# A change to a kernel

A Trainium2 kernel in raw Bass. Each change is traced through the code before it is run; then its result is given, and at the end why.

## The inputs

From the reference program:

~~~python
kernel_name = 'mk_macaron_d1_jaxref_r4_01ad4f'
~~~

The reference program's inputs, by name, type and shape:

~~~text
L0_attn_hidden_states: float32 [2, 2048, 256]
L0_attn_Wq: float32 [512, 256]
L0_attn_bq: float32 [512]
L0_attn_Wk: float32 [512, 256]
L0_attn_bk: float32 [512]
L0_attn_Wv: float32 [512, 256]
L0_attn_bv: float32 [512]
L0_attn_Wo: float32 [256, 512]
L0_attn_bo: float32 [256]
L0_ffn_w_gate: float32 [704, 256]
L0_ffn_w_up: float32 [704, 256]
L0_ffn_w_down: float32 [256, 704]
~~~

## The kernel

This version passes the check below. Parts that the changes do not touch are left out, as marked.

~~~python
from contextlib import ExitStack
import numpy as np
import concourse.bass as bass
from concourse import mybir
F32 = mybir.dt.float32
F32R = mybir.dt.float32r
ALU = mybir.AluOpType
ACT = mybir.ActivationFunctionType
AX_X = mybir.AxisListType.X
P = 128
BLOCK = 16
SIX = 6.0
# ... lines 13 to 18 left out
def macaron_kernel(nc, x_in, wq, bq, wk, bk, wv, bv, wo, bo, w_gate, w_up, w_down, out):
    T, D = x_in.shape
    I = w_gate.shape[0]
    E = wq.shape[0]
    B = 2
    S = T // B
    NT = T // P
    NS = S // P
    KD = D // P
    KE = E // P
    G = 2 * I
    GT = G // P
# ... lines 31 to 33 left out
    HK = I // P
    HR = I - HK * P
# ... lines 36 to 46 left out
    assert HR == 64 and G == GT * P and GT * D == 4 * I and E == 4 * P and NS == 16
    ctx = ExitStack()
    with ctx:
        def sb(name, shape, dt=F32, at=ctx):
            return at.enter_context(nc.sbuf_tensor(name, shape, dt))
        def ps(name, shape):
            return ctx.enter_context(nc.psum_tensor(name, shape, F32))
        def sem(name):
            return ctx.enter_context(nc.semaphore(name))
        x = sb("x", [P, NT, D])
        ident = sb("ident", [P, P])
        w1_hi = sb("w1_hi", [P, KD, G], F32R)
        w1_lo = sb("w1_lo", [P, KD, G], F32R)
        wd_hl = sb("wd_hl", [P, HK + 1, 2 * D], F32R)
# ... lines 61 to 92 left out
        T_hi = sb("T_hi", [P, 2, HK + 1 + KD, P], F32R, at=ffn)
        T_lo = sb("T_lo", [P, 2, HK + KD, P], F32R, at=ffn)
# ... lines 95 to 121 left out
        xn = sb("xn", [P, 4, D], at=att)
        plain = ExitStack()
        xk = sb("xk", [P, NS, D], at=plain)
        s_buf = sb("s_buf", [P, 2, NS, QT * P], at=plain)
        plain.close()
        p_hi = sb("p_hi", [P, NS, QT * P], F32R, at=att)
        p_lo = sb("p_lo", [P, 2, NS, QT * P], F32R, at=att)
        v_hl = sb("v_hl", [P, NS, VW], F32R, at=att)
        m2 = sb("m2", [P, QT], at=att)
        shift = sb("shift", [P, QT], at=att)
        rinv = sb("rinv", [P, QT], at=att)
        ctx.enter_context(att)
        bank5 = ps("bank5", [P, 5, 512])
        bank2 = ps("bank2", [P, 2, 512])
        bank_b = ps("bank_b", [P, 512])
        bank4 = bank5[:, 0:4, :]
        bank_a = bank5[:, 4, :]
        value_banks = (bank_a, bank_b[:])
        top_bank = bank2[:, 0, :]
        shift_bank = bank2[:, 1, 0:QT * P]
        flat5 = bank5[:].rearrange("p a n -> p (a n)")
        gu = flat5[:, 0:G]
        yabs = flat5[:, 3 * 512:3 * 512 + Z]
        dn = bank_b[:, 0:D]
        dn_last = bank4[:, 1, 0:D]
        wabs = (flat5[:, 3 * 512:3 * 512 + I], bank2[:].rearrange("p a n -> p (a n)")[:, 0:I])
        m_bank = bank4[:, 2, :]
        woT_bank = (bank_b[:], bank2[:, 0, :])
        nv_bank = bank_b[:]
        rk_sum, bv_sum = bank4[:, 2, 0:D], bank4[:, 2, D:2 * D]
        bq_sum = bank2[:, 0, 0:1 + KD]
        ident_set, ident_done, half_set, neg_set = (sem("ident_set"), sem("ident_done"), sem("half_set"),
                                                    sem("neg_set"))
        gate_in, up_in, wd_in = sem("gate_in"), sem("up_in"), sem("wd_in")
        qk_in, wv_in, wo_in, b_in = sem("qk_in"), sem("wv_in"), sem("wo_in"), sem("b_in")
        x_parts = ((0, 4), (4, 8), (8, 16), (16, 24), (24, 32))
        x_in_s = [sem(f"x_in{n}") for n in range(len(x_parts))]
        wc = {k: sem("w_" + k) for k in ("amax", "up", "neg", "inv", "y", "abs", "rnd", "grid", "q", "T", "hi",
                                         "sub", "lo")}
        aw = {k: sem("aw_" + k) for k in ("bcast", "woT", "woT_s", "m", "m_hi", "m_sub", "m_lo", "nv", "nv_hi",
                                          "nv_sub", "nv_lo", "bq", "bq_s", "rows", "rows_s", "bias")}
        x_tot, x_nm, x_var, x_eps = sem("x_tot"), sem("x_nm"), sem("x_var"), sem("x_eps")
        stat_set, mv_done, g_stats, g_rstd, g_nmr = (sem("stat_set"), sem("mv_done"), sem("g_stats"),
                                                     sem("g_rstd"), sem("g_nmr"))
# ... lines 166 to 171 stand in the diff
        T_done, hi_done, sub_done, lo_done = sem("T_done"), sem("hi_done"), sem("sub_done"), sem("lo_done")
        first_lo, late_lo = sem("first_lo"), sem("late_lo")
        dn_done, down_done, x_new, x_last = sem("dn_done"), sem("down_done"), sem("x_new"), sem("x_last")
        o_eps, o_rstd, o_nmr = sem("o_eps"), sem("o_rstd"), sem("o_nmr")
        xk_done, xk2_done, kT_done, khi_done, klo_done = (sem("xk_done"), sem("xk2_done"), sem("kT_done"),
                                                          sem("khi_done"), sem("klo_done"))
        r_done, r_std, rb_done = sem("r_done"), sem("r_std"), sem("rb_done")
        v_done, vhi_done, vlo_done, ones_set = sem("v_done"), sem("vhi_done"), sem("vlo_done"), sem("ones_set")
        q_done, qhi_done, qlo_done, xb_done = sem("q_done"), sem("qhi_done"), sem("qlo_done"), sem("xb_done")
        s_done, evac_done, top_done, topT_done, m_done = (sem("s_done"), sem("evac_done"), sem("top_done"),
                                                          sem("topT_done"), sem("m_done"))
        sh_done, spread_done, diff_done, exp_done = (sem("sh_done"), sem("spread_done"), sem("diff_done"),
                                                    sem("exp_done"))
        phi_done, plo_done, pv_done, ri_done, x_att = (sem("phi_done"), sem("plo_done"), sem("pv_done"),
                                                       sem("ri_done"), sem("x_att"))
        stored = sem("stored")
        sixths = sem("sixths")
        block = ctx.enter_context(nc.Block())
        def blocks(ap):
            return ap.rearrange("p (b k) -> p b k", k=BLOCK)
        def spread(ap, n):
            return ap.unsqueeze(2).to_broadcast([P, n, BLOCK])
        def ffn_rounds(step, first):
            for c in range(first, NT + 2):
                step(c, c % 2)
        def hidden(k):
            return between(k, 0, NT - 1)
        def ahead(k):
            return between(k, -LEAD, NT - LEAD - 1)
        def chain(k):
            return between(k, -LEAD, NT - 1)
        def number(f, k):
            return NCH * f + k + LEAD + 1
        def number_lo(f, k):
            return (NCH - 2) * f + k + LEAD + 1
        def late(k):
            return k >= NT - 2
        def T_bank(k):
            return bank5[:, 0:2, :] if k == NT - 2 else bank2[:]
        def early(k):
            return isinstance(k, int) and k < 0
        def yabs_of(k, lo, hi):
            return yabs_x[:] if early(k) else yabs[:, lo:hi]
        def keys_bank(b, g):
# ... lines 216 to 236 left out
        def part(c):
            return 0 if hidden(c) else I, Z if ahead(c) else I
        def weight_groups():
            for j in range(0, GT, 4):
                tiles = range(j, min(j + 4, GT))
                cols = slice(j * P, (tiles[-1] + 1) * P)
                for kd in range(KD):
                    yield ([wraw[:, t * D + kd * P:t * D + (kd + 1) * P] for t in tiles],
                           w1_hi[:, kd, cols], w1_lo[:, kd, cols], -(-(tiles[-1] + 1) * D // I))
            for k in range(0, HK + 1, 2):
                yield ([wraw[:, GT * D + dh * I + q * P:GT * D + dh * I + (q + 1) * P] if q < HK else wst[:, dh, :]
                        for q in (k, k + 1) for dh in range(KD)],
                       wd_hl[:, k:k + 2, 0:D], wd_hl[:, k:k + 2, D:], NW)
# ... lines 250 to 258 left out
        def _(sp):
# ... lines 260 to 275 left out
            for n, b in enumerate((bq, bk, bv)):
# ... lines 277 to 293 left out
        def _(pool):
# ... lines 295 to 337 left out
            def weight_q(i):
# ... lines 339 to 343 left out
                if i >= 4:
                    for half in range(2):
                        last = nc.gpsimd.tensor_tensor(
                            out=blocks(wst[:, i - 4, half * HR:(half + 1) * HR]),
                            in0=blocks(wgrid[:, i % 2, HK * P:I]),
                            in1=spread(wsm[:, 2, i * HB + HK * P // BLOCK:(i + 1) * HB], HR // BLOCK), op=ALU.mult)
# ... lines 350 to 359 left out
            def ffn_step(f):
# ... lines 361 to 370 left out
                def quantised(k, par):
# ... lines 372 to 377 left out
                    if hidden(k):
                        pieces += [(0, I, 0), (I - HR, I, I)]
                    for lo, hi, to in pieces:
                        nb = (hi - lo) // BLOCK
                        last = nc.gpsimd.tensor_tensor(out=blocks(zq[:, to:to + hi - lo]), in0=blocks(grid[:, lo:hi]),
                                                       in1=spread(s_neg[:, par, lo // BLOCK:hi // BLOCK], nb),
                                                       op=ALU.mult)
                    last.then_inc(zq_done, 1)
                def step(c, par):
                    if hidden(c - 1) and c < NT:
                        residual(c - 1, 1 - par)
                    if hidden(c + 2) and ahead(c + 2):
# ... lines 390 to 463 left out
        def _(dve):
# ... lines 465 to 483 left out
                c = slice(first * HB, last * HB)
                nc.vector.tensor_reduce(out=wsm[:, 0, c], in_=blocks(wraw[:, first * I:last * I]), axis=AX_X,
                                        op=ALU.max, apply_absolute_value=True).then_inc(wc["amax"], 1)
                dve.wait_ge(wc["amax"], n)
                nc.vector.tensor_scalar(out=wsm[:, 1, c], in0=wsm[:, 0, c], scalar1=TINY * SIX, scalar2=INV_SIX_UP,
                                        op0=ALU.max, op1=ALU.mult).then_inc(wc["up"], 1)
                nc.vector.tensor_scalar(out=wsm[:, 2, c], in0=wsm[:, 0, c], scalar1=TINY * SIX, scalar2=-1.0 / SIX,
                                        op0=ALU.max, op1=ALU.mult).then_inc(wc["neg"], 1)
                dve.wait_ge(wc["up"], n)
                nc.vector.reciprocal(wsm[:, 3, c], wsm[:, 1, c]).then_inc(wc["inv"], 1)
                dve.wait_ge(wc["inv"], n)
            def weight_y(i):
                if i >= 2:
                    dve.wait_ge(wc["abs"], i - 1)
                    dve.wait_ge(wc["rnd"], i - 1)
                nc.vector.tensor_tensor(out=blocks(wy[:, i % 2, :]), in0=blocks(wraw[:, i * I:(i + 1) * I]),
                                        in1=spread(wsm[:, 3, i * HB:(i + 1) * HB], HB),
                                        op=ALU.mult).then_inc(wc["y"], 1)
            def weight_grid(i):
                wabs_i = wabs[i % 2 if i < 4 else 0]
                dve.wait_ge(wc["y"], i + 1)
                dve.wait_ge(wc["abs"], i + 1)
                if i:
                    dve.wait_ge(wc["grid"], i)
                nc.vector.scalar_tensor_tensor(out=wrnd[:], in0=wabs_i, scalar=ROUND, in1=wy[:, i % 2, :],
                                               op0=ALU.max, op1=ALU.add).then_inc(wc["rnd"], 1)
                dve.wait_ge(wc["rnd"], i + 1)
                if i >= 2:
                    dve.wait_ge(wc["q"], i - 1)
                nc.vector.scalar_tensor_tensor(out=wgrid[:, i % 2, :], in0=wabs_i, scalar=ROUND, in1=wrnd[:],
                                               op0=ALU.max, op1=ALU.subtract).then_inc(wc["grid"], 1)
            def row_term(t):
                if t:
                    dve.wait_ge(r_done, t)
                nc.vector.scalar_tensor_tensor(out=st_junk[:, 1, :], in0=x[:, t, :], scalar=nmean[:, t:t + 1],
                                               in1=rk_row[:], op0=ALU.add, op1=ALU.mult,
                                               accum_out=r_all[:, t:t + 1]).then_inc(r_done, 1)
            def row_terms_whole(b):
                t = slice(b * NS, (b + 1) * NS)
                dve.wait_ge(r_done, (b + 1) * NS)
                nc.vector.tensor_tensor(out=r_all[:, t], in0=r_all[:, t], in1=rstd[:, t],
                                        op=ALU.mult).then_inc(r_std, 1)
                dve.wait_ge(r_std, b + 1)
                nc.vector.tensor_scalar(out=r_all[:, t], in0=r_all[:, t], scalar1=r0[:], scalar2=None,
                                        op0=ALU.add).then_inc(rb_done, 1)
# ... lines 529 to 534 stand in the diff
                    lo, hi = part(k)
                    n = slice(lo // BLOCK, hi // BLOCK)
                    if hi == Z:
                        dve.wait_ge(xn_done, NT * f + k + LEAD + 1)
                    if lo == 0:
                        dve.wait_ge(gu_read, NT * f + k + 1)
                    nc.vector.tensor_reduce(out=amax[:, n], in_=blocks(z[:, lo:hi]), axis=AX_X, op=ALU.max,
                                            apply_absolute_value=True).then_inc(amax_done, 1)
                    dve.wait_ge(amax_done, number(f, k))
                    nc.vector.scalar_tensor_tensor(out=s_up[:, n], in0=amax[:, n], scalar=TINY * SIX,
                                                   in1=c_up[:, n], op0=ALU.max, op1=ALU.mult).then_inc(up_done, 1)
                    if f or between(k, 2 - LEAD, NT - 1):
                        dve.wait_ge(zq_done, number(f, k) - 2)
                    nc.vector.scalar_tensor_tensor(out=s_neg[:, par, n], in0=amax[:, n], scalar=TINY * SIX,
                                                   in1=c_neg[:, n], op0=ALU.max, op1=ALU.mult)
                    dve.wait_ge(up_done, number(f, k))
                    if between(k, 1, NT - 1) and ahead(k - 1):
                        dve.wait_ge(yx_done, NT * f + k + LEAD)
                    nc.vector.reciprocal(s_inv[:, n], s_up[:, n]).then_inc(inv_done, 1)
                def to_grid(k):
                    lo, hi = part(k)
                    if lo == 0:
                        dve.wait_ge(y_done, NT * f + k + 1)
                    if hi == Z:
                        dve.wait_ge(yx_done, NT * f + k + LEAD + 1)
                    dve.wait_ge(abs_done, number(f, k))
                    nc.vector.scalar_tensor_tensor(out=rounded[:, lo:hi], in0=yabs_of(k, lo, hi), scalar=ROUND,
                                                   in1=y[:, lo:hi], op0=ALU.max,
                                                   op1=ALU.add).then_inc(rnd_done, 1)
                    dve.wait_ge(rnd_done, number(f, k))
                    if f or between(k, 1 - LEAD, NT - 1):
                        dve.wait_ge(zq_done, number(f, k) - 1)
                    nc.vector.scalar_tensor_tensor(out=grid[:, lo:hi], in0=yabs_of(k, lo, hi), scalar=ROUND,
                                                   in1=rounded[:, lo:hi], op0=ALU.max,
                                                   op1=ALU.subtract).then_inc(grid_done, 1)
                def scaled(k):
                    lo, hi = part(k)
                    dve.wait_ge(inv_done, number(f, k))
                    if lo == I:
                        nc.vector.tensor_tensor(out=blocks(y[:, I:Z]), in0=blocks(z[:, I:Z]),
                                                in1=spread(s_inv[:, HB:ZB], D // BLOCK),
                                                op=ALU.mult).then_inc(yx_done, 1)
                    else:
                        nc.vector.tensor_tensor(out=blocks(y[:, 0:I]), in0=blocks(z[:, 0:I]),
# ... lines 579 to 581 left out
                def blocks_of(c, par):
# ... lines 583 to 588 left out
                    if f and hidden(c) and not late(c):
# ... lines 590 to 601 left out
                def lower_first(k, par):
                    dve.wait_ge(hi_done, number(f, k))
                    nc.vector.tensor_tensor(out=T_lo[:, par, 0:4, :],
                                            in0=bank2[:, 0, :].rearrange("p (n t) -> p n t", t=P),
                                            in1=T_hi[:, par, 0:4, :].bitcast(F32),
                                            op=ALU.subtract).then_inc(first_lo, 1)
                def lower_late(k, par):
                    bank = T_bank(k).rearrange("p a (n t) -> p (a n) t", t=P)
                    dve.wait_ge(hi_done, number(f, k))
                    nc.vector.tensor_tensor(out=T_lo[:, par, 0:HK, :], in0=bank[:, 0:HK, :],
                                            in1=T_hi[:, par, 0:HK, :].bitcast(F32), op=ALU.subtract)
                    nc.vector.tensor_tensor(out=T_hi[HR:P, par, HK + KD, :], in0=bank[HR:P, HK + KD, :],
                                            in1=T_hi[HR:P, par, HK + KD, :].bitcast(F32),
# ... lines 615 to 623 left out
                def residual_last():
                    dve.wait_ge(dn_done, NT * (f + 1))
                    nc.vector.scalar_tensor_tensor(out=x[:, NT - 1, :], in0=dn_last, scalar=0.5, in1=x[:, NT - 1, :],
                                                   op0=ALU.mult, op1=ALU.add).then_inc(x_last, 1)
                def step(c, par):
# ... lines 629 to 631 left out
                    if hidden(c + 3):
# ... lines 633 to 819 left out
        def _(act):
            act.wait_ge(ident_done, 1)
            nc.scalar.activation(neg_ident[:], ident[:], ACT.Copy, scale=-1.0).then_inc(neg_set, 1)
            def upper_group(n):
                _, hi_dst, lo_dst, _ = groups[n]
                act.wait_ge(wc["T"], n + 1)
                nc.scalar.activation(hi_dst, group_bank(n, hi_dst), ACT.Copy).then_inc(wc["hi"], 1)
            def lower_group(n):
                _, hi_dst, lo_dst, _ = groups[n]
                act.wait_ge(wc["sub"], n + 1)
                nc.scalar.activation(lo_dst, group_bank(n, hi_dst), ACT.Copy).then_inc(wc["lo"], 1)
# ... lines 831 to 895 left out
                minus_mean(t, n)
                variance_of(t, n)
            def keys_upper(b, g):
                act.wait_ge(kT_done, b * NG + (g + 1))
                if b:
                    act.wait_ge(s_done, CH * HQ)
                nc.scalar.activation(k_hi[:, :, g * 512:(g + 1) * 512], keys_bank(b, g),
                                     ACT.Copy).then_inc(khi_done, 1)
            def keys_normalised(t):
                act.wait_ge(o_nmr, t // 4 + 1)
                nc.scalar.activation(keys_input(0, t // 4, t % 4), x[:, t, :], ACT.Identity, scale=rstd[:, t:t + 1],
                                     bias=nmr[:, t:t + 1]).then_inc(xk_done, 1)
            def new_statistics(n):
                act.wait_ge(x_att, QT * (n + 1))
                for t in range(QT * n, QT * (n + 1)):
                    statistics(t, NT + t)
            def ffn_step(f):
                def absolute(k):
                    lo, hi = part(k)
                    if lo == 0:
                        act.wait_ge(y_done, NT * f + k + 1)
                    if hi == Z:
                        act.wait_ge(yx_done, NT * f + k + LEAD + 1)
                    if f or between(k, 1 - LEAD, NT - 1):
                        act.wait_ge(grid_done, number(f, k) - 1)
                    nc.scalar.activation(yabs_of(k, lo, hi), y[:, lo:hi], ACT.Abs, scale=ROUND).then_inc(abs_done, 1)
                def down_out(t, par):
                    act.wait_ge(dn_done, NT * f + t + 1)
                    if f or between(t, 2, NT - 1):
                        act.wait_ge(x_new, (NT - 1) * f + t - 1)
                    nc.scalar.activation(down[:, par, :], dn, ACT.Copy, scale=0.5).then_inc(down_done, 1)
                def bank_of(k):
                    return T_bank(k).rearrange("p a (n t) -> p (a n) t", t=P)
                def chain_upper(k, par):
                    bank = bank_of(k)
                    t = slice(0, HK + 1 + KD) if hidden(k) else slice(HK, HK + KD)
                    act.wait_ge(T_done, number(f, k))
                    nc.scalar.activation(T_hi[:, par, t, :], bank[:, t, :], ACT.Copy).then_inc(hi_done, 1)
                def chain_rest(k, par):
                    bank = bank_of(k)
                    t = slice(4 if f else 0, HK + KD) if hidden(k) else slice(HK, HK + KD)
                    act.wait_ge(sub_done, number_lo(f, k))
                    last = nc.scalar.activation(T_lo[:, par, t, :], bank[:, t, :], ACT.Copy)
                    if hidden(k):
# ... lines 940 to 946 stand in the diff
                def normalise(t):
                    if f:
                        act.wait_ge(nmr_done, t // QT + 1)
                    else:
                        act.wait_ge(g_nmr, t // 4 + 1)
                    if f or between(t, 1, NT - 1):
                        act.wait_ge(yx_done, NT * f + t)
                    nc.scalar.activation(z[:, I:Z], x[:, t, :], ACT.Identity, scale=rstd[:, bass.ds(t, 1)],
                                         bias=nmr[:, bass.ds(t, 1)]).then_inc(xn_done, 1)
                def step(c, par):
                    measured = f == 0 and 0 <= c - 2 < NT - 2
                    extra = f == 0
                    if chain(c + 1):
                        absolute(c + 1)
                    if late(c) and chain(c):
                        chain_upper(c, par)
                    if extra and c == NT - 1:
                        keys_upper(0, 0)
                    if hidden(c - 1) and c < NT:
                        down_out(c - 1, 1 - par)
                    if measured:
                        act.wait_ge(x_new, c - 1)
                        mean_of(c - 2, c - 2)
                    if c < 0:
                        silu_gate(c + 3)
                    if extra and c == 0:
                        upper_group(G1 + 2)
                    if chain(c) and not late(c):
                        chain_upper(c, par)
                    if extra and c == -1:
                        upper_group(G1)
                    if extra and c == 0:
# ... lines 979 to 984 stand in the diff
                        nv_upper()
                    if extra and c == -1:
                        upper_group(G1 + 1)
                        lower_group(G1)
                        lower_group(G1 + 1)
                    if measured:
# ... lines 991 to 998 stand in the diff
                        nv_lower()
                    if extra and 14 <= c < 14 + NS:
                        keys_normalised(c - 14)
                    if extra and c == NT - 1:
                        nc.scalar.activation(warm[:], mhalf[:, 0:1], ACT.Exp)
                        bias_rows()
                return step, normalise, absolute, chain_upper, chain_rest, silu_gate
            step, normalise, absolute, chain_upper, chain_rest, silu_gate = ffn_step(0)
            weight_abs(0)
            weight_abs(1)
            x_means(0)
            x_variances(0)
            weight_abs(2)
            weight_abs(3)
            normalise(0)
            m_upper()
            upper_group(0)
            upper_group(1)
            lower_group(0)
            lower_group(1)
            normalise(1)
            absolute(-4)
            m_lower()
            upper_group(2)
            upper_group(3)
            lower_group(2)
            lower_group(3)
            upper_group(4)
            upper_group(5)
            chain_upper(-4, 0)
            lower_group(4)
            lower_group(5)
            chain_rest(-4, 0)
            normalise(2)
            absolute(-3)
            weight_abs(4)
            x_means(1)
            normalise(3)
            x_variances(1)
            absolute(-2)
            silu_gate(0)
            chain_upper(-3, 1)
            query_bias()
            woT_out(0)
# ... lines 1043 to 1047 left out
            step2, normalise, absolute, chain_upper, chain_rest, silu_gate = ffn_step(1)
# ... lines 1049 to 1157 left out
            silu_gate(0)
# ... lines 1159 to 1163 left out
        def _(pe):
# ... lines 1165 to 1188 left out
                for e in range(KD):
                    last = product(bq_sum[:, 1 + e:2 + e], wk_s[:, :, e * P:(e + 1) * P], bq_col)
                last.then_inc(aw["bq"], 1)
            def transpose_wo(n):
                pe.wait_ge(wo_in, 16)
                for j in (2 * n, 2 * n + 1):
                    for ft in range(KD):
                        last = transpose(woT_bank[n][:, (j % 2) * D + ft * P:(j % 2) * D + (ft + 1) * P],
                                         wo_s[:, ft, :].rearrange("f (p j) -> f j p", j=KE)[:, j, :])
                last.then_inc(aw["woT"], 1)
            def value_output_product(dt):
                if dt == 0:
                    pe.wait_ge(aw["woT_s"], 2)
                    pe.wait_ge(wv_in, 16)
                product(nv_bank[:, dt * D:(dt + 1) * D], wv_s[:, :, dt * P:(dt + 1) * P], woT,
                        dt == 0).then_inc(aw["nv"], 1)
            def value_output_lower():
                pe.wait_ge(aw["nv_hi"], 1)
                nc.tensor.matmul(nv_bank.rearrange("p (a d) -> p a d", d=D), lhsT=neg_ident[:], rhs=nv[:, :, 0:D],
                                 start=False, stop=True, skip_group_check=True).then_inc(aw["nv_sub"], 1)
            def key_bias_row():
                pe.wait_ge(aw["bcast"], 1)
                product(rk_sum, bkB, wq_s).then_inc(aw["rows"], 1)
            def value_bias_row():
                product(bv_sum, bvB, woT, False).then_inc(aw["rows"], 1)
            def weight_lower(n):
                _, hi_dst, _, _ = groups[n]
                pe.wait_ge(wc["hi"], n + 1)
                nc.tensor.matmul(group_bank(n, hi_dst), lhsT=neg_ident[:], rhs=hi_dst, start=False, stop=True,
                                 skip_group_check=True).then_inc(wc["sub"], 1)
            def transpose_group(n):
                srcs, hi_dst, _, pieces = groups[n]
                pe.wait_ge(wc["q"], pieces)
                if n < G1:
                    if n >= 3:
                        pe.wait_ge(wc["lo"], n - 2)
                elif n == G1:
                    pe.wait_ge(aw["nv_lo"], 1)
                elif n == G1 + 2:
                    pe.wait_ge(wc["lo"], n - 1)
                to = group_bank(n, hi_dst)
                for a, src in enumerate(srcs):
                    dst = (to[:, a * P:(a + 1) * P] if n < G1 else
                           to[:, a // KD, (a % KD) * P:(a % KD + 1) * P])
# ... lines 1233 to 1252 stand in the diff
                x_cols = [(HK + kd, Z + HR - D + kd * P) for kd in range(KD)]
                cols = x_cols
                if hidden(c):
                    cols = [(n, n * P) for n in range(HK)] + x_cols + [(HK + KD, HK * P)]
                for m, (n, col) in enumerate(cols):
                    last = transpose_to(T_bank(c)[:, n // 4, (n % 4) * P:(n % 4 + 1) * P],
                                        zq[:, col:col + P], m == 0 or n == 4)
                last.then_inc(T_done, 1)
            def chain_lower(f, c, par):
                pe.wait_ge(hi_done, number(f, c))
                if hidden(c):
                    for bank in range(1 if f else 0, 2):
                        last = nc.tensor.matmul(bank2[:, bank, :], lhsT=neg_ident[:],
                                                rhs=T_hi[:, par, 4 * bank:4 * bank + 4, :],
                                                start=False, stop=True, skip_group_check=True)
                else:
                    last = nc.tensor.matmul(bank2[:, 1, P:3 * P], lhsT=neg_ident[:],
                                            rhs=T_hi[:, par, HK:HK + KD, :],
                                            start=False, stop=True, skip_group_check=True)
                last.then_inc(sub_done, 1)
            def ffn_step(f):
                def step(c, par):
# ... lines 1275 to 1290 stand in the diff
                    if extra and c == -2:
                        value_output_product(0)
                    if extra and c == -1:
                        transpose_group(G1)
# ... lines 1295 to 1302 stand in the diff
                    chain_lower(f, c, par)
                    if extra and c == -2:
                        value_output_product(1)
                    if extra and c == -1:
                        transpose_group(G1 + 1)
# ... lines 1308 to 1323 stand in the diff
                    transpose_chain(f, NT - 1)
                    if f == 0:
                        transpose_keys(0, 0)
# ... lines 1327 to 1335 stand in the diff
            def transpose_keys(b, g):
                if b:
                    pe.wait_ge(xk2_done, 4 * (g + 1))
                else:
                    pe.wait_ge(xk_done, 4 * (g + 1))
                to = keys_bank(b, g)
                for kd in range(KD):
                    for a in range(4):
                        last = transpose(to[:, kd, a * P:(a + 1) * P], keys_input(b, g, a)[:, kd * P:(kd + 1) * P])
                last.then_inc(kT_done, 1)
            def rounds(f, first):
                step, last_two = ffn_step(f)
                for c in range(first, NT - 2):
                    step(c, c % 2)
                last_two()
            key_query_product()
            transpose_group(0)
            transpose_group(1)
            weight_lower(0)
            weight_lower(1)
            key_query_lower()
            transpose_group(2)
            transpose_group(3)
            weight_lower(2)
            weight_lower(3)
            transpose_group(4)
            transpose_group(5)
            transpose_chain(0, -4)
            weight_lower(4)
            weight_lower(5)
            chain_lower(0, -4, 0)
# ... lines 1367 to 1373 stand in the diff
            chain_lower(0, -3, 1)
            pe.wait_ge(aw["bq_s"], 2)
            transpose_wo(1)
            rounds(0, -2)
            def queries(n):
                b, g = n // HQ, n % HQ
                pe.wait_ge(klo_done, b * NG + g // 2 + 1)
                if n == 0:
                    pe.wait_ge(x_last, 1)
                elif n == 1:
                    pe.wait_ge(klo_done, NG)
                elif n == HQ:
                    pe.wait_ge(m_done, HQ)
                else:
                    pe.wait_ge(evac_done, CH * (n - 1) + 5)
                    pe.wait_ge(top_done, tops(n - 1, 4))
                cols = slice(g * QT * P, (g + 1) * QT * P)
                terms = [(m, kk, kd) for kd in range(KD)
                         for m, kk in ((m_hi, k_hi), (m_hi, k_lo), (m_lo, k_hi))]
                for e in range(KD):
                    for i, (m, kk, kd) in enumerate(terms):
                        last = nc.tensor.matmul(query_bank(n)[:, e * QT * P:(e + 1) * QT * P],
                                                lhsT=m[:, kd, e * P:(e + 1) * P], rhs=kk[:, kd, cols],
                                                start=e == 0 and i == 0, stop=i == len(terms) - 1,
                                                skip_group_check=True)
                last.then_inc(q_done, 1)
            def values(b, h):
                pe.wait_ge(klo_done, b * NG + h // 2 + 1)
                if h >= 2:
                    pe.wait_ge(vlo_done, CH * b + h - 1)
                elif b:
                    pe.wait_ge(x_att, NS)
                elif h:
                    pe.wait_ge(down_done, NT - 1)
                for a in range(2):
                    t = slice((2 * h + a) * P, (2 * h + a + 1) * P)
                    terms = [(kk, kd, half) for kd in range(KD)
                             for kk, half in ((k_hi, 0), (k_hi, D), (k_lo, 0))]
                    for i, (kk, kd, half) in enumerate(terms):
                        last = nc.tensor.matmul(value_bank(h)[:, a, :], lhsT=kk[:, kd, t],
                                                rhs=nv[:, kd, half:half + D], start=i == 0 and a == 0,
                                                stop=i == len(terms) - 1, skip_group_check=True)
                last.then_inc(v_done, 1)
            def scores(n, c):
# ... lines 1418 to 1430 left out
                for a in range(2):
                    t = slice((2 * c + a) * P, (2 * c + a + 1) * P)
                    terms = [(kk, q, kd) for kd in range(KD)
                             for kk, q in ((k_hi, q_hi), (k_hi, q_lo), (k_lo, q_hi))]
                    for i, (kk, q, kd) in enumerate(terms):
                        last = nc.tensor.matmul(score_bank(c)[:, a, :], lhsT=kk[:, kd, t], rhs=q[:, n % 2, kd, :],
                                                start=i == 0 and a == 0, stop=i == len(terms) - 1,
                                                skip_group_check=True)
                last.then_inc(s_done, 1)
            def transpose_top(n):
# ... lines 1441 to 1447 left out
                for a in range(QT):
                    for half in range(2):
                        last = transpose_to(top_bank[:, (2 * a + half) * P:(2 * a + half + 1) * P],
                                            top[:, half, a * P:(a + 1) * P], a == 0 and half == 0)
# ... lines 1452 to 1504 left out
            values(0, 7)
            scores(0, 7)
            scores(1, 0)
            transpose_top(0)
            scores(1, 1)
            scores(1, 2)
            spread_shift(0)
            for c in range(3, CH):
                scores(1, c)
            for n in range(1, NQ):
                if n == HQ - 1:
                    pe.wait_ge(evac_done, CH * n + 6)
                    pe.wait_ge(top_done, tops(n, 5))
                    transpose_keys(1, 0)
                elif n + 1 < NQ:
                    queries(n + 1)
                transpose_top(n)
                weighted_values(n - 1, 0)
                weighted_values(n - 1, 1)
                spread_shift(n)
                for c in range(2, CH):
                    if n == HQ - 1 and c == 2:
                        queries(HQ)
                    if n == HQ - 1 and c == 3:
                        transpose_keys(1, 1)
                    if n == HQ - 1 and c == 5:
                        pe.wait_ge(klo_done, NG + 1)
                        transpose_keys(1, 2)
                    if n == HQ - 1 and c == 7:
                        pe.wait_ge(klo_done, NG + 2)
                        transpose_keys(1, 3)
                    weighted_values(n - 1, c)
                if n + 1 < NQ:
                    for c in range(CH):
                        scores(n + 1, c)
                        if n == HQ and c >= 2:
                            values(1, c - 2)
                    if n == HQ:
                        values(1, CH - 2)
                        values(1, CH - 1)
            n = NQ - 1
            ramp = ffn_step(1)[0]
            pe.wait_ge(diff_done, CH * NQ)
            transpose_chain(1, -4)
            weighted_values(n, 0)
# ... lines 1550 to 1556 stand in the diff
            weighted_values(n, 3)
            weighted_values(n, 4)
            ramp(-2, 0)
            weighted_values(n, 5)
            weighted_values(n, 6)
            ramp(-1, 1)
            weighted_values(n, 7)
            rounds(1, 0)
_INS = ['L0_attn_hidden_states', 'L0_attn_Wq', 'L0_attn_bq', 'L0_attn_Wk', 'L0_attn_bk', 'L0_attn_Wv',
        'L0_attn_bv', 'L0_attn_Wo', 'L0_attn_bo', 'L0_ffn_w_gate', 'L0_ffn_w_up', 'L0_ffn_w_down']
def kernel(**inputs):
    import concourse.bacc as _bacc
    from concourse.bass_utils import run_bass_kernel_spmd as _run
    nc = _bacc.Bacc("TRN2", target_bir_lowering=False, num_devices=1)
    arrays, args = {}, []
    for name in _INS:
        a = np.ascontiguousarray(inputs[name])
        if a.ndim == 3:
            a = a.reshape(-1, a.shape[-1])
        arrays[f"in_{name}"] = a
        args.append(nc.dram_tensor(f"in_{name}", a.shape, mybir.dt.from_np(a.dtype), kind="ExternalInput").ap())
    out = nc.dram_tensor("out_0", arrays[f"in_{_INS[0]}"].shape, F32, kind="ExternalOutput").ap()
    macaron_kernel(nc, *args, out)
    r = _run(nc, [arrays], core_ids=[0])
    return r.results[0]["out_0"].reshape(np.shape(inputs[_INS[0]]))
~~~

## The check

Each version is built for the chip and then run in the instruction-level simulator with its race detector on. The run must end, and the outputs must be finite and agree with the reference within bounds. A version can fail by a data race, a semaphore race, a deadlock, NaN or inf, wrong values, a read of memory that it has not written, or a refusal by the build. The simulator fills memory that was never written with NaN and refuses most reads of bytes that still belong to an earlier tile. The race detector takes semaphore waits and drains, with what follows from them, as order. Queue order serves between TensorE's matmuls and transposes, except in the row-tile case below; on another engine it does not order a compute instruction's write after an earlier compute instruction's read, whatever the distance. It also counts as data races, when nothing orders them, two engines on one PSUM bank and 32-partition quadrant, reads included; two matmuls from different row tiles of one tiling mode into one bank and quadrant; and two Pool instructions in which different Q7 cores both read or both write the same 16 partitions, the cores being counted from each operand's start partition. A wait on an engine's compute instruction covers its earlier compute instructions. Most reads of SBUF or PSUM bytes last written under another tensor's name are refused, padding included.

## Change 1, to the kernel above

~~~diff
--- before.py
+++ after.py
@@ -166,6 +166,7 @@
         total_done, nmean_done, stats_done = sem("total_done"), sem("nmean_done"), sem("stats_done")
         var_eps, rstd_done, nmr_done = sem("var_eps"), sem("rstd_done"), sem("nmr_done")
         gu_done, silu_done, gu_read, xn_done = sem("gu_done"), sem("silu_done"), sem("gu_read"), sem("xn_done")
+        gate_done = sem("gate_done")
         amax_done, up_done, inv_done = sem("amax_done"), sem("up_done"), sem("inv_done")
         y_done, yx_done, abs_done = sem("y_done"), sem("yx_done"), sem("abs_done")
         rnd_done, grid_done, zq_done = sem("rnd_done"), sem("grid_done"), sem("zq_done")
@@ -529,6 +530,7 @@
             def ffn_step(f):
                 def product(t):
                     dve.wait_ge(silu_done, NT * f + t + 1)
+                    dve.wait_ge(gu_done, NT * f + t + 1)
                     nc.vector.tensor_tensor(out=z[:, 0:I], in0=gu[:, I:G], in1=silu[:],
                                             op=ALU.mult).then_inc(gu_read, 1)
                 def scales(k, par):
@@ -940,7 +942,7 @@
                         last = nc.scalar.activation(T_hi[HR:P, par, HK + KD, :], bank[HR:P, HK + KD, :], ACT.Copy)
                     last.then_inc(lo_done, 1)
                 def silu_gate(t):
-                    act.wait_ge(gu_done, NT * f + t + 1)
+                    act.wait_ge(gate_done, NT * f + t + 1)
                     if f or between(t, 1, NT - 1):
                         act.wait_ge(gu_read, NT * f + t)
                     nc.scalar.activation(silu[:], gu[:, 0:I], ACT.Silu).then_inc(silu_done, 1)
@@ -979,6 +981,8 @@
                         lower_group(G1 + 2)
                     if measured:
                         minus_mean(c - 2, c - 2)
+                    if c >= 0 and hidden(c + 3):
+                        silu_gate(c + 3)
                     if chain(c) and not late(c):
                         chain_rest(c, par)
                     if extra and c == -2:
@@ -991,8 +995,6 @@
                         variance_of(c - 2, c - 2)
                     if f and c == 2:
                         new_statistics(NQ - 1)
-                    if c >= 0 and hidden(c + 3):
-                        silu_gate(c + 3)
                     if c + 7 < NT:
                         normalise(c + 7)
                     if extra and c == -2:
@@ -1233,20 +1235,27 @@
                     last = transpose_to(dst, src, a == 0)
                 last.then_inc(wc["T"], 1)
             pe.wait_ge(neg_set, 1)
-            def gate_up(par, columns):
-                for lo, hi in columns:
-                    terms = [(T, kd, w) for kd in range(KD)
-                             for T, w in ((T_hi, w1_hi), (T_hi, w1_lo), (T_lo, w1_hi))]
-                    for n, (T, kd, w) in enumerate(terms):
-                        last = nc.tensor.matmul(gu[:, lo:hi], lhsT=T[:, par, HK + kd, :], rhs=w[:, kd, lo:hi],
-                                                start=n == 0, stop=n == len(terms) - 1)
-                return last
-            def project_down(par, dn):
-                terms = [(T_hi, k if k < HK else HK + KD, k, half) for k in range(HK + 1) for half in (0, D)]
-                terms += [(T_lo, k, k, 0) for k in range(HK)]
+            def gate_up(par, part):
+                lo, hi = ((0, 512), (512, 1024), (1024, G))[part]
+                terms = [(T, kd, w) for kd in range(KD)
+                         for T, w in ((T_hi, w1_hi), (T_hi, w1_lo), (T_lo, w1_hi))]
+                for n, (T, kd, w) in enumerate(terms):
+                    last = nc.tensor.matmul(gu[:, lo:hi], lhsT=T[:, par, HK + kd, :], rhs=w[:, kd, lo:hi],
+                                            start=n == 0, stop=n == len(terms) - 1)
+                if part == 1:
+                    last.then_inc(gate_done, 1)
+                if part == 2:
+                    last.then_inc(gu_done, 1)
+            def project_down_first(par, dn):
+                terms = [(k, half) for k in range(HK) for half in (0, D)]
+                for n, (k, half) in enumerate(terms):
+                    nc.tensor.matmul(dn, lhsT=T_hi[:, par, k, :], rhs=wd_hl[:, k, half:half + D],
+                                     start=n == 0, stop=False)
+            def project_down_rest(par, dn):
+                terms = [(T_hi, HK + KD, HK, half) for half in (0, D)] + [(T_lo, k, k, 0) for k in range(HK)]
                 for n, (T, k, wk, half) in enumerate(terms):
                     last = nc.tensor.matmul(dn, lhsT=T[:, par, k, :], rhs=wd_hl[:, wk, half:half + D],
-                                            start=n == 0, stop=n == len(terms) - 1)
+                                            start=False, stop=n == len(terms) - 1)
                 last.then_inc(dn_done, 1)
             def transpose_chain(f, c):
                 pe.wait_ge(zq_done, number(f, c))
@@ -1275,16 +1284,19 @@
                     gated = c + 3 < NT
                     extra = f == 0
                     pe.wait_ge(lo_done, number_lo(f, c) - 1)
-                    if f and hidden(c - 1):
-                        pe.wait_ge(first_lo, c)
                     if extra and c == -1:
                         value_output_lower()
+                    if gated:
+                        pe.wait_ge(gu_read, NT * f + c + 3)
+                        gate_up(1 - par, 0)
                     if gated and c < 0:
-                        pe.wait_ge(gu_read, NT * f + c + 3)
-                        gate_up(1 - par, ((0, 512), (512, 1024), (1024, G))).then_inc(gu_done, 1)
+                        gate_up(1 - par, 1)
+                        gate_up(1 - par, 2)
                     if extra and c == 0:
                         transpose_group(G1 + 2)
                         pe.wait_ge(wc["lo"], G1 + 2)
+                    if f and hidden(c - 1):
+                        pe.wait_ge(first_lo, c)
                     if f and c == 0:
                         pe.wait_ge(x_att, NT)
                     transpose_chain(f, c)
@@ -1295,8 +1307,7 @@
                     if extra and c == 0:
                         weight_lower(G1 + 2)
                     if gated and c >= 0:
-                        pe.wait_ge(gu_read, NT * f + c + 3)
-                        gate_up(1 - par, ((0, 512),))
+                        gate_up(1 - par, 1)
                     if extra and c == NT - 3:
                         pe.wait_ge(gu_read, NT)
                         key_bias_row()
@@ -1308,16 +1319,17 @@
                         weight_lower(G1)
                         weight_lower(G1 + 1)
                     if gated and c >= 0:
-                        gate_up(1 - par, ((512, 1024), (1024, G))).then_inc(gu_done, 1)
+                        gate_up(1 - par, 2)
                     if hidden(c):
-                        pe.wait_ge(lo_done, number_lo(f, c))
-                        if f:
-                            pe.wait_ge(first_lo, c + 1)
                         if f or c:
                             pe.wait_ge(down_done, (NT - 1) * f + c)
                         else:
                             pe.wait_ge(wc["lo"], len(groups))
-                        project_down(par, dn)
+                        project_down_first(par, dn)
+                        pe.wait_ge(lo_done, number_lo(f, c))
+                        if f:
+                            pe.wait_ge(first_lo, c + 1)
+                        project_down_rest(par, dn)
                 def last_two():
                     pe.wait_ge(gu_read, NT * (f + 1))
                     transpose_chain(f, NT - 2)
@@ -1327,9 +1339,11 @@
                         value_bias_row()
                     pe.wait_ge(late_lo, 2 * f + 1)
                     pe.wait_ge(down_done, (NT - 1) * f + NT - 2)
-                    project_down(0, dn)
+                    project_down_first(0, dn)
+                    project_down_rest(0, dn)
                     pe.wait_ge(late_lo, 2 * f + 2)
-                    project_down(1, dn_last)
+                    project_down_first(1, dn_last)
+                    project_down_rest(1, dn_last)
                     if f == 0:
                         transpose_keys(0, 1)
                 return step, last_two
@@ -1367,7 +1381,8 @@
             pe.wait_ge(wc["lo"], G1)
             pe.wait_ge(aw["m_lo"], 1)
             pe.wait_ge(lo_done, number_lo(0, -4))
-            gate_up(0, ((0, 512), (512, 1024), (1024, G))).then_inc(gu_done, 1)
+            for columns in range(3):
+                gate_up(0, columns)
             transpose_chain(0, -3)
             transpose_wo(0)
             query_bias()
@@ -1550,7 +1565,8 @@
             chain_lower(1, -4, 0)
             weighted_values(n, 1)
             pe.wait_ge(lo_done, number_lo(1, -4))
-            gate_up(0, ((0, 512), (512, 1024), (1024, G))).then_inc(gu_done, 1)
+            for columns in range(3):
+                gate_up(0, columns)
             transpose_chain(1, -3)
             weighted_values(n, 2)
             chain_lower(1, -3, 1)
~~~

### Trace

1. Hunks in order.
- New semaphore `gate_done`.
- DVE `product` gains `dve.wait_ge(gu_done, NT * f + t + 1)`.
- ACT `silu_gate` waits on `gate_done` instead of `gu_done`.
- ACT `step`: `silu_gate(c + 3)` for c >= 0 moves above `chain_rest` and the statistics work.
- PE `gate_up` becomes three single-part calls over `gu`. Part 1 increments `gate_done`, part 2 `gu_done`.
- `project_down` splits into first (T_hi, 0..HK-1) and rest, on `dn`.
- PE `step`: part 0 moves before `transpose_chain`, and the `first_lo` and `lo_done` waits move later.
- `last_two` and the two start-up `gate_up` calls take the new form.

2. Sizes. T_hi has HK+1+KD slots and the full path covers banks 0 and 1 of `bank2` with four slots each, so HK+1+KD is 8. `bq_sum`, the D-wide halves and `GT * D == 4 * I` with G = 2I give D = 256, KD = 2. So HK = 5, I = 5*128+64 = 704, G = 1408, GT = 11. `gu` is columns 0..1407 of `flat5`: part 0 is bank 0, part 1 bank 1, part 2 (1024..1407) bank 2. `yabs` starts at column 1536, bank 3.

3. Does Silu read something part 2 is still writing? `silu[:], gu[:, 0:I]` reads columns 0..703, banks 0 and 1. `gate_done` rides on the last matmul of part 1, and the Trainium skill's TensorE page says matmuls complete in program order, so part 0 is covered too. While ACT reads banks 0 and 1, PE part 2 writes bank 2 only. The PSUM page sets the collision by bank and quadrant, so a different bank is clean. The 512:1024 split puts all of bank 1 before the increment, including up columns 704..1023.

4. Does `product` see finished up columns? It reads `gu[:, I:G]`, banks 1 and 2. Silu no longer implies part 2, but `dve.wait_ge(gu_done, NT * f + t + 1)` does. Silu's own read of bank 1 ended before `silu_done`, so ACT and DVE do not meet there. In the other direction, silu(t) waits `gu_read` at NT*f+t before touching bank 1 or overwriting `silu`. At t = 0, f = 1, that is NT. Both operands of the multiply are unchanged.

5. Counts. f = 0: the start-up loop gives gate 1 (t = 0). `rounds(0, -2)` gives c = -2 (t = 1), c = -1 (t = 2), c = 0 (t = 3), and so on to c = NT-4 (t = NT-1). That is NT increments of each semaphore, one per tile. f = 1: start-up gives NT+1, the ramps NT+2 and NT+3, and `rounds(1, 0)` continues to 2NT. `silu_gate(t)` wants NT*f+t+1: matched at first, middle and last. All increments come from PE in its own order, so no other increment can satisfy a wait.

6. Part 0 moved before `transpose_chain`: are its operands ready? In step c it reads `T_hi[:, 1 - par, HK + kd]` and the same T_lo slots, written by chain c-1, whose x part belongs to tile c+3. `pe.wait_ge(lo_done, number_lo(f, c) - 1)` still stands first in the step, and `chain_rest(c-1)` follows `chain_upper(c-1)` on ACT, so one wait covers both. Next writer of that half: `chain_upper(c+1)`, which waits T_done of c+1, issued after all three parts of step c.

7. Is bank 0 free at that point? `pe.wait_ge(gu_read, NT * f + c + 3)` moved along with part 0; product(c+2) finished after silu(c+2). Parts 1 and 2 sit later on the queue without a wait of their own; nothing reads `gu` between part 0 and part 1, and Silu, which may read `gu` between part 1 and part 2, does not touch bank 2. For f = 1, c = 0, part 0 now precedes `x_att` NT. Bank 0 was already rewritten in ramps -2 and -1, and the last attention sum stands in `top_bank` (in `bank2`) and `bank_b`, so the early write does not meet the attention sum. `transpose_group(G1 + 2)` at c = 0, f = 0 now follows part 0. The body of `group_bank` is left out. Its printed waits tie group G1 to `nv_lo`, hence to `bank_b`, and G1+2 to group G1's `lo`; the c < 0 trips already interleaved `gu` writes with G1.

8. The `first_lo` wait moved below the gate parts. It guards DVE's read of `bank2[:, 0, :]`. The gate parts touch neither `bank2` nor T_lo slots 0..3, and the wait still precedes `transpose_chain(f, c)`, the first writer of that bank.

9. `project_down_first` before `lo_done`. It reads `T_hi[:, par, 0..4]`. `chain_lower(f, c, par)` earlier in the step waits `hi_done` at number(f, c), which covers `chain_upper(c)`. Could a later write hit those slots? `chain_rest` rewrites only `T_hi[HR:P, par, HK + KD, :]`, slot 7, and that slot is read only in rest, behind `lo_done`. T_lo 0..4 is also only in rest, behind `lo_done` and, for f = 1, `first_lo` at c+1. The `down_done` wait, or `wc["lo"]` at c = 0, f = 0, now stands before the first write of `dn` (at c = 0, f = 1 it is the earlier `x_att` wait that frees `bank_b`), so `bank_b` is free and `wd_hl` is filled. `first_mm` comes once, at n == 0 of first; no other PE write to `bank_b` lies between the halves, so the bits survive. Term sets: 10 + 2 + 5 = 17, the same as 12 + 5 before.

10. Does the new order lock? Step c on PE: part 0 needs product(c+2), queued on DVE ahead of its step-c work as far as printed (the DVE step body is left out). It needs silu(c+2), ACT step c-1, and `gu_done` from PE step c-1. Then `transpose_chain(c)` needs zq of c, from the previous trip's grid. Part 1 raises `gate_done`. ACT step c runs `chain_upper(c)` (needs T_done, already issued), then silu(c+3) (needs part 1), then `chain_rest(c)`. `chain_lower(c)` needs `hi_done`, which precedes silu on ACT. No arrow points back. `down_out(c-1)` precedes silu on ACT, so `down_done` arrives without `chain_rest(c)`. At c = 0, f = 0, silu(2) is in ACT step -1, so part 0's wait for gu_read 3 does not depend on `upper_group(G1 + 2)`.

11. Did an old wait carry an order now lost? `silu_done` no longer covers `chain_rest(c)` or `variance_of`. T_lo has its own `lo_done`, read by PE. DVE's T_lo writes are slots 0..3 for f = 1, which ACT skips through `4 if f`. The overwrite of `z[:, 0:I]` by product(t): its last readers are DVE's own `scales` and `scaled` of tile t-1, and DVE's own `amax_done` and `y_done` waits order it after them. Those waits are as strong as before. Statistics consumers stand in left-out lines, under their own semaphores.

12. `last_two`: both halves follow the same `late_lo` and `down_done` waits. The parameter `part` shadows the function only inside `gate_up`, which does not call it, and no printed caller uses a return value now.

13. Weighing: no fault found. The riskiest new access is Silu reading banks 0 and 1 while part 2 is in flight. It is closed by the 1024 boundary in `gate_up` and, for the consumer, by `dve.wait_ge(gu_done, NT * f + t + 1)`. What remains is the unseen DVE step order and any left-out code that leaned on `silu_done`. The forecast is a pass.

Verdict before the run: it passes the check (chance of passing: 85 in 100).

### Result

The version passed the check. It also gave the right result on a Trainium2 chip.

## Why change 1 passed

A near version failed with a data race:

~~~text
PsumBankConflict: PSUM bank conflict (core 0): Activation WRITE(bank5) and the earlier PE WRITE(bank5) both use PSUM bank 4, partitions 0-31, and nothing orders them: the earlier instruction is PE instruction #5183 and engine Activation is only synchronized with PE instructions through #5162.
Prior Instruction I-13355 :  PE Matmult out=[dt.float32@bank5_set+2048:[[2560, 128], [1, 258]]] in=[dt.float32r@v_hl_set+6682:[[8224, 128], [1, 258]], dt.float32r@p_lo_set+3328:[[8192, 128], [1, 128]]] start_tensor_calc=False stop_tensor_calc=False tile_size=(128, 128) tile_position=(0, 0) 
[cut]
~~~

From that version to this one:

~~~diff
--- before.py
+++ after.py
@@ -1382,6 +1382,6 @@
             pe.wait_ge(aw["m_lo"], 1)
             pe.wait_ge(lo_done, number_lo(0, -4))
-            for n in range(3):
-                gate_up(0, n)
+            for columns in range(3):
+                gate_up(0, columns)
             transpose_chain(0, -3)
             transpose_wo(0)
@@ -1566,6 +1566,6 @@
             weighted_values(n, 1)
             pe.wait_ge(lo_done, number_lo(1, -4))
-            for n in range(3):
-                gate_up(0, n)
+            for columns in range(3):
+                gate_up(0, columns)
             transpose_chain(1, -3)
             weighted_values(n, 2)
~~~

The easiest place to break is the three-part `gate_up` loop in the attention tail. There `n = NQ - 1` is live: `weighted_values(n, 0)` stands before the loop and `weighted_values(n, 2)` to `weighted_values(n, 7)` after it. The passing version writes `for columns in range(3):`, so `n` survives.

The near version wrote `for n in range(3):`. Python's loop rebinds the name, so later calls got n = 2. The message's later accesses fit. Its PE write is at element 2048 of `bank5`, with `v_hl` offset 6682 = 13 × 514 and `p_lo` offset 3328 = 13 × 256. That is tile 13 in the first half of `p_lo`, likely `weighted_values(2, 6)`. Activation's write to bank 4 is likely `absolute`: `yabs` covers elements 1536 to 2495, banks 3 and 4. The body of `weighted_values` is left out, so how n = 2 brings its write to bank 4 is not shown. The bank rule is the PSUM page's and the message's.

The same loop at the start-up site rebinds `n` with no printed use before the next `for n in range(1, NQ)`, so nothing printed shows harm there.

The pipelining itself holds. `gate_done` rides on part 1's last matmul, which completes banks 0 and 1 for Silu, and `dve.wait_ge(gu_done, NT * f + t + 1)` covers bank 2 for `product`.

The trace in hindsight. Steps 3 and 4 decided the pipelining, and hold. No step looked at the loop names, though step 12 checked the shadowing of `part`; the risk that the near version met was therefore missed. Step 11 is false in "DVE's T_lo writes are slots 0..3 for f = 1": `lower_late` writes `T_lo[:, par, 0:HK, :]`, slots 0 to 4, for the late tiles; the closing does not depend on it. Step 9 is false in "that slot is read only in rest": `chain_lower` also reads `T_hi` slots 4 to 7 for bank 1 of `bank2`, and `chain_rest` waits for its `sub_done` before it rewrites slot 7, so the step's conclusion stands. Step 10 rests on the left-out DVE step body, step 7 on the left-out `group_bank`, step 11 on unseen statistics lines; the simulator pass settles these for this version, and the chip run gave right values.

To carry over. When one call is unrolled into a loop inside a long straight-line function, check that the loop variable does not rebind a name that later calls use as a tile or count index.
